# A change to a kernel

A Trainium2 kernel in raw Bass. Each change is traced through the code before it is run; then its result is given, and at the end why.

## The inputs

From the reference program:

~~~python
kernel_name = 'mk_gnn_ffn_d2_gnn_r8_13be2c'
~~~

The reference program's inputs, by name, type and shape:

~~~text
x: float32 [2500, 1024]
src: int32 [40000]
dst: int32 [40000]
edge_weight: float32 [40000]
L0_gnn_W: float32 [1024, 1024]
L0_ffn_ln1_g: float32 [1024]
L0_ffn_ln1_b: float32 [1024]
L0_ffn_w1: float32 [512, 1024]
L0_ffn_b1: float32 [512]
L0_ffn_ln2_g: float32 [512]
L0_ffn_ln2_b: float32 [512]
L0_ffn_w2: float32 [1024, 512]
L0_ffn_b2: float32 [1024]
L1_gnn_W: float32 [4, 1024, 256]
L1_gnn_a_l: float32 [4, 256]
L1_gnn_a_r: float32 [4, 256]
L1_ffn_router_w: float32 [1024, 8]
L1_ffn_router_b: float32 [8]
L1_ffn_sw1: float32 [1024, 256]
L1_ffn_sb1: float32 [256]
L1_ffn_sw2: float32 [256, 1024]
L1_ffn_sb2: float32 [1024]
L1_ffn_rw1: float32 [8, 1024, 256]
L1_ffn_rb1: float32 [8, 256]
L1_ffn_rw2: float32 [8, 256, 1024]
L1_ffn_rb2: float32 [8, 1024]
~~~

## The kernel

This version passes the check below. Parts that the changes do not touch are left out, as marked.

~~~python
from contextlib import ExitStack
import concourse.bass as bass
from concourse import mybir
F32 = mybir.dt.float32
F32R = mybir.dt.float32r
BF16 = mybir.dt.bfloat16
I32 = mybir.dt.int32
U32 = mybir.dt.uint32
ALU = mybir.AluOpType
ACT = mybir.ActivationFunctionType
AX = mybir.AxisListType
P = 128
N_NODES = 2500
N_EDGES = 40000
D = 1024
# ... lines 16 to 20 left out
NPAD = NT * P
EP, EC = 125, 320
GT = 2
NG = (N_EDGES + NT * (GT * P - 1)) // (GT * P)
# ... lines 25 to 28 left out
HEADS = 4
HF = D // HEADS
SLOPE = 0.2
BIG = 1e30
EXPERTS = 8
EH = 256
TOPK = 2
# ... lines 36 to 41 left out
class Steps:
    def __init__(self, eng, sem):
        self.eng, self.sem, self.n = eng, sem, 0
    def done(self, ins):
        ins.then_inc(self.sem, 1)
# ... lines 47 to 50 left out
def at_least(eng, sem, value):
    if not isinstance(value, int) or value > 0:
        eng.wait_ge(sem, value)
class Item:
# ... lines 55 to 57 left out
    def buf(self, count):
        return self.off % count
    def turn(self, count):
        return self.j * (self.unroll // count) + self.off // count
def in_steps(eng, count, unroll, body, steps=None, per_step=0, lead=1):
    turns = count // unroll
    assert turns * unroll == count
    def step(j, b, first, last):
        def item(lag):
            if (first and b < lag) or (last and b >= lag):
                return None
            return Item(j, unroll, b - lag)
        body(item, b)
    for j in range(lead):
        for b in range(unroll):
            step(j, b, j == 0, False)
    entry = steps.n if steps else 0
    with eng.Fori(lead, turns - 1) as j:
        if steps:
            steps.n = entry + (j - lead) * (unroll * per_step)
        for b in range(unroll):
            step(j, b, False, False)
    if steps:
        steps.n = entry + (turns - 1 - lead) * unroll * per_step
    for b in range(unroll):
        step(turns - 1, b, False, False)
    for b in range(unroll):
        step(turns, b, False, True)
# ... lines 86 to 117 left out
def projection_vector(nc, dve, r, st, x_of, x_wait, extra=None):
    v = nc.vector
    def body(item, b):
        it = item(0)
# ... lines 122 to 129 left out
        it = item(1)
# ... lines 131 to 137 left out
        it = item(0)
        if it:
# ... lines 140 to 142 left out
            v.scalar_tensor_tensor(out=r.nmr[:, k:k + 1], in0=r.mv[:, k, 0:1], scalar=-1.0,
                                   in1=r.rstd[:, k:k + 1], op0=ALU.mult, op1=ALU.mult).then_inc(r.rstd_ready, 1)
        it = item(3)
# ... lines 146 to 153 left out
def projection_scalar(nc, act, r, x_of, x_wait, eps):
    s = nc.scalar
    def body(item, b):
        it = item(0)
# ... lines 158 to 161 left out
        it = item(1)
# ... lines 163 to 168 left out
        it = item(0)
# ... lines 170 to 177 left out
        it = item(3)
        if it:
# ... lines 180 to 182 left out
            s.copy(r.zout[:, k, HALF:D], r.z[:, k, 1, :]).then_inc(r.out_a, 1)
# ... lines 184 to 192 left out
    def body(item, b):
        it = item(1)
        if it:
            k = it.buf(2)
            pe.wait_ge(r.xn_ready, it.i + 1)
            at_least(pe, r.lo_ready, it.i)
            for c in range(KD):
                tr = t.transpose(r.turned[:, c // 4, (c % 4) * P:(c % 4 + 1) * P],
                                 r.xn[:, k, c * P:(c + 1) * P], ident[:])
            tr.then_inc(r.turned_ready, 1)
        it = item(2)
        if it:
            k = it.buf(2)
            pe.wait_ge(r.lo_ready, it.i + 1)
            pe.wait_ge(r.hi_ready, it.i + 1)
            at_least(pe, r.out_v, it.i - 1)
            at_least(pe, r.out_a, it.i - 1)
            if extra:
                extra(it)
            for h in range(2):
                mm = split_products(t, r.z[:, k, h, :], lambda c: (r.hi[:, k, c, :], r.lo[:, k, c, :]),
                                    lambda c: (w_hi[:, c, h * HALF:(h + 1) * HALF], w_lo[:, c, h * HALF:(h + 1) * HALF]), KD)
            mm.then_inc(r.z_ready, 1)
# ... lines 216 to 222 left out
    def body(item, b):
        it = item(0)
        if it and load:
            load_rows(it)
        it = item(3)
        if it:
            k = it.buf(2)
            sp.wait_ge(r.out_v, it.i + 1)
            sp.wait_ge(r.out_a, it.i + 1)
            sp.dma_start(z_dram[bass.ds(it.i * P, P), :], r.zout[:, k, :]).then_inc(r.stored[k], 16)
# ... lines 233 to 239 left out
        earlier=sb("earlier", [P, P], BF16), ones=sb("ones", [P, P], BF16),
# ... lines 241 to 291 left out
def stage_sort_and_project(nc, g):
    with ExitStack() as ctx:
        a = Alloc(nc, ctx)
        sb, sem = a.sb, a.sem
        r = projection_tiles(a, "z0", True)
# ... lines 297 to 317 left out
        staged, merge_used = sem("staged"), sem("merge_used")
        scattered = [sem(f"scattered{k}") for k in range(LISTS)]
        merged_in = [sem(f"merged_in{k}") for k in range(LISTS)]
        scatter_pace, v_done = sem("scatter_pace"), sem("v_done")
# ... lines 322 to 352 left out
        def _(pool):
# ... lines 354 to 366 left out
            def scatter_columns(i):
                for half in range(2):
                    turn = i * 2 + half
                    cols = bass.ds(turn * LISTS, LISTS)
                    q.tensor_copy(staged_row[0:EP, half, :], row_i[0:EP, cols])
                    q.tensor_copy(staged_pay[0:EP, half, :, :], payload[0:EP, cols, :]).then_inc(staged, 1)
                    pool.wait_ge(staged, turn + 1)
# ... lines 374 to 401 left out
        def _(act):
            s = nc.scalar
            act.wait_ge(pool_ready, 3)
            for c in range(KD):
                act.wait_ge(raw_in[c % 2], 16 * (c // 2 + 1))
                s.copy(w_hi[:, c, :], raw[:, c % 2, :]).then_inc(w_split, 1)
            projection_scalar(nc, act, r, lambda it: r.x_ring[:, it.buf(2), :],
                              lambda e, it: e.wait_ge(r.x_in[it.buf(2)], (it.turn(2) + 1) * 16), g.eps)
            for m in range(8):
                act.wait_ge(quant_turned, m + 1)
                if m < 4:
                    out = g.t1[:, :, m * P:(m + 1) * P]
                    src = r.turned[:].rearrange("p h (c n) -> p (h c) n", n=P)
                else:
                    out = g.t2[:, :, (m - 4) * 2 * P:(m - 3) * 2 * P].rearrange("p c (a n) -> p a c n", a=2)
                    src = r.turned[:].rearrange("p a (c n) -> p a c n", n=P)
                s.copy(out, src).then_inc(quant_kept, 1)
        @block.vector
        def _(dve):
# ... lines 421 to 447 left out
            projection_vector(nc, dve, r, st, lambda it: r.x_ring[:, it.buf(2), :],
                              lambda e, it: e.wait_ge(r.x_in[it.buf(2)], (it.turn(2) + 1) * 16))
# ... lines 450 to 458 left out
            st.link(v.tensor_scalar(g.unit[:], o.counts[:, 0, 0:2], 1.0 / (HID * D), 1e-5, ALU.mult, ALU.max))
            st.link(v.reciprocal(g.scale[:], g.unit[:]))
            for m in range(8):
# ... lines 462 to 464 left out
                v.tensor_scalar(cut[:], raw[:, n % 2, :], sc, -0.5, ALU.mult, ALU.is_lt)
                if m:
                    dve.wait_ge(quant_turned, m)
                v.tensor_scalar(quant[:], raw[:, n % 2, :], sc, 0.5, ALU.mult, ALU.is_gt).then_inc(raw_used, 1)
# ... lines 469 to 472 left out
            for c in range(KD):
                n = KD + 16 + c
                arrived(n)
                for side in range(2):
                    ins = v.tensor_tensor(att_prod[:], raw[:, n % 2, :], att[:, side, :], ALU.mult)
                    if side:
                        ins.then_inc(raw_used, 1)
                        dve.wait_ge(raw_used, n + 1)
                    else:
                        st.link(ins)
                    st.link(v.tensor_reduce(att_w[:, c, side * HEADS:(side + 1) * HEADS],
                                            att_prod[:].rearrange("p (h f) -> p h f", h=HEADS), AX.X, ALU.add))
            st.link(v.tensor_copy(g.att_hi[:], att_w[:]))
            st.link(v.tensor_tensor(g.att_lo[:], att_w[:], g.att_hi[:].bitcast(F32), ALU.subtract))
            dve.wait_ge(merged_in[0], 16)
            total = merged[:, 0].rearrange("p t k -> p (t k)")
            for k in range(1, LISTS):
                dve.wait_ge(merged_in[k], 16)
                v.tensor_tensor(total, total, merged[:, (0, 1, 2, 1)[k]].rearrange("p t k -> p (t k)"),
                                ALU.add).then_inc(merge_used, 1)
                dve.wait_ge(merge_used, k)
# ... lines 494 to 512 stand in the diff
                slot = it.buf(4) * GT + q
                pool.indirect_dma_start(
                    out=r.rows[:, slot, :], out_offset=None, in_=table,
                    in_offset=bass.IndirectOffsetOnAxis(ap=r.staged[:, it.buf(4), q:q + 1], axis=0),
                ).then_inc(r.gathered[slot], 16)
    in_steps(pool, NG, 4, body)
def stage_first_graph(nc, g):
    with ExitStack() as ctx:
        a = Alloc(nc, ctx)
        r = Named(
            rows=a.sb("g0_rows", [P, 4 * GT, D]), staged=a.sb("g0_staged", [P, 4, GT], I32),
            gathered=[a.sem(f"g0_gathered{k}") for k in range(4 * GT)],
            **{s: a.sem(f"g0_{s}") for s in ("staged_ready", "multiplied", "pace")})
        share = a.sb("g0_share", [P, 4, P])
        goes = a.sb("g0_goes", [P, 4, P], F32R)
        scaled_hi, scaled_lo = a.sb("g0_scaled_hi", [P, 2, D], F32R), a.sb("g0_scaled_lo", [P, 2, D], F32R)
        sums = a.psum("g0_sums", [P, 4, 2, HALF])
        pads_ready, x_in = a.sem("g0_pads_ready"), [a.sem("g0_x_in0"), a.sem("g0_x_in1")]
        share_ready, added, scaled_ready, split_ready = (
            a.sem(f"g0_{n}") for n in ("share_ready", "added", "scaled_ready", "split_ready"))
        x_flat = g.x_all[:].rearrange("p t d -> p (t d)")
        block = ctx.enter_context(nc.Block())
        @block.sync
        def _(sp):
            full = (NT - 1) * P
            sp.dma_start(g.x_all[:, 0:NT - 1, :], g.x[0:full, :].rearrange("(t p) d -> p t d", p=P)).then_inc(x_in[0], 16)
            sp.wait_ge(pads_ready, 1)
            sp.dma_start(g.x_all[0:LAST, NT - 1, :], g.x[full:N_NODES, :]).then_inc(x_in[1], 16)
# ... lines 541 to 556 stand in the diff
                    act.wait_ge(r.gathered[k * GT + 1], (it.turn(4) + 1) * 16)
                    at_least(act, r.multiplied, it.i - 1)
                    act.sem_inc(r.pace, 1)
                    s.activation(scaled_hi[:, m, :], r.rows[:, k * GT + 1, :], ACT.Copy,
                                 scale=g.weight[:, bass.ds(it.i * GT + 1, 1)]).then_inc(scaled_ready, 1)
            in_steps(act, NG, 4, body, lead=2)
        @block.tensor
        def _(pe):
            def body(item, b):
                it = item(3)
                if it:
                    k, m = it.buf(4), it.buf(2)
                    pe.wait_ge(share_ready, it.i + 1)
                    at_least(pe, added, it.i - 3)
                    pe.wait_ge(r.gathered[k * GT], (it.turn(4) + 1) * 16)
                    for h in range(2):
                        nc.tensor.matmul(sums[:, k, h, :], share[:, k, :],
                                         r.rows[:, k * GT, h * HALF:(h + 1) * HALF], start=True, stop=False)
                    pe.wait_ge(split_ready, it.i + 1)
                    for h in range(2):
                        for n, part in enumerate((scaled_hi, scaled_lo)):
                            mm = nc.tensor.matmul(sums[:, k, h, :], goes[:, k, :],
                                                  part[:, m, h * HALF:(h + 1) * HALF], start=False, stop=n == 1)
                    mm.then_inc(r.multiplied, 1)
            in_steps(pe, NG, 4, body, lead=2)
        @block.vector
        def _(dve):
# ... lines 584 to 586 left out
            def body(item, b):
                it = item(2)
                if it:
                    k, m = it.buf(4), it.buf(2)
                    dve.wait_ge(scaled_ready, it.i + 1)
                    at_least(dve, r.multiplied, it.i - 1)
                    dve.sem_inc(r.pace, 1)
                    v.scalar_tensor_tensor(out=scaled_lo[:, m, :], in0=r.rows[:, k * GT + 1, :],
                                           scalar=g.weight[:, bass.ds(it.i * GT + 1, 1)],
                                           in1=scaled_hi[:, m, :].bitcast(F32), op0=ALU.mult,
                                           op1=ALU.subtract).then_inc(split_ready, 1)
                it = item(4)
                if it:
                    tile = dve.value_load(g.ntile[0:1, bass.ds(it.i, 1)], min_val=0, max_val=NT - 1)
                    to = x_flat[:, bass.ds(tile * D, D)]
                    dve.wait_ge(r.multiplied, it.i + 1)
                    at_least(dve, added, it.i)
                    v.tensor_tensor(to, to, sums[:, it.buf(4)].rearrange("p h n -> p (h n)"), ALU.add).then_inc(added, 1)
                it = item(0)
                if it:
# ... lines 607 to 611 left out
                    v.tensor_scalar(goes[:, k, :], g.iota1[:], g.place[:, bass.ds(it.i * GT + 1, 1)], None,
                                    ALU.is_equal).then_inc(share_ready, 1)
            in_steps(dve, NG, 4, body, lead=2)
def stage_first_ffn(nc, g):
    with ExitStack() as ctx:
# ... lines 617 to 635 left out
        (small_in, weights_ready, mv_ready, std_ready, rstd_ready, rows_ready, turned_ready, cols_ready, split_ready,
         h1_ready, pre_ready, hidden_ready, mv2_ready, std2_ready, rows2_ready, turned2_ready, cols2_ready,
         split2_ready, h2_ready, shifted, x_ready, stored, v_done, pace) = (sem(n) for n in (
# ... lines 639 to 652 left out
            def body(item, b):
                it = item(4)
                if it:
                    sp.wait_ge(x_ready, it.i + 1)
                    sp.dma_start(g.x2[bass.ds(it.i * P, P), :], x_tile(it)).then_inc(stored, 16)
# ... lines 658 to 664 left out
            def body(item, b):
                it = item(0)
                if it:
                    pool.wait_ge(rows_ready, it.i + 1)
                    pool.sem_inc(pace, 1)
                    nc.gpsimd.tensor_tensor(x_tile(it), x_tile(it), b2[:], ALU.add).then_inc(shifted, 1)
            in_steps(pool, NT, 4, body, lead=2)
        @block.tensor
        def _(pe):
            t = nc.tensor
            pe.wait_ge(weights_ready, 2)
            def body(item, b):
# ... lines 677 to 686 left out
                if it:
                    k = it.buf(2)
                    pe.wait_ge(split_ready, it.i + 1)
# ... lines 690 to 715 left out
        def _(act):
            s = nc.scalar
            s.copy(t1[:].rearrange("p c n -> p (c n)"), g.t1[:].rearrange("p c n -> p (c n)")).then_inc(weights_ready, 1)
            act.wait_ge(small_in, 96)
            def body(item, b):
# ... lines 721 to 731 left out
                if it:
                    act.wait_ge(turned_ready, it.i + 1)
                    at_least(act, split_ready, it.i)
                    for c in range(KD):
                        ins = s.activation(cols[:, c, :], turned[:, c // 4, (c % 4) * P:(c % 4 + 1) * P],
                                           ACT.Identity, bias=shift1[:, c:c + 1], scale=gain1[:, c:c + 1])
                    ins.then_inc(cols_ready, 1)
# ... lines 739 to 752 left out
                if it:
                    act.wait_ge(turned2_ready, it.i + 1)
                    at_least(act, split2_ready, it.i)
                    for c in range(KH):
                        ins = s.activation(cols2[:, c, :], turned2[:, c * P:(c + 1) * P], ACT.Identity,
                                           bias=shift2[:, c:c + 1], scale=gain2[:, c:c + 1])
                    ins.then_inc(cols2_ready, 1)
            in_steps(act, NT, 4, body, lead=2)
        @block.vector
        def _(dve):
# ... lines 763 to 766 left out
            def body(item, b):
# ... lines 768 to 783 left out
                if it:
# ... lines 785 to 788 left out
                    v.tensor_scalar(rows2[:], hidden[:, k, :], mv2[:, 0:1], rstd2[:, 0:1], ALU.subtract,
                                    ALU.mult).then_inc(rows2_ready, 1)
                it = item(0)
                if it:
# ... lines 793 to 795 left out
                    v.scalar_tensor_tensor(out=nmr[:, k:k + 1], in0=mv[:, k, 0:1], scalar=-1.0,
                                           in1=rstd[:, k:k + 1], op0=ALU.mult, op1=ALU.mult).then_inc(rstd_ready, 1)
                it = item(1)
                if it:
# ... lines 800 to 803 left out
                    v.tensor_tensor(lo[:, k], cols[:], hi[:, k].bitcast(F32), ALU.subtract).then_inc(split_ready, 1)
                it = item(2)
                if it:
# ... lines 807 to 809 left out
                    v.scalar_tensor_tensor(out=pre[:, k, :], in0=h1[:, k, :], scalar=g.unit[:, 0:1], in1=b1[:],
                                           op0=ALU.mult, op1=ALU.add).then_inc(pre_ready, 1)
# ... lines 812 to 826 left out
def stage_attention_projection(nc, g):
    with ExitStack() as ctx:
        a = Alloc(nc, ctx)
        r = projection_tiles(a, "z1", False)
# ... lines 831 to 834 left out
        raw_in, raw_used, w_split, el_stored, v_done = (a.sem(f"z1_{n}") for n in (
# ... lines 836 to 845 left out
        def _(sp):
            for c in range(KD):
                if c:
                    sp.wait_ge(raw_used, c)
                sp.dma_start(raw[:, 0, :].rearrange("p (h f) -> p h f", h=HEADS), w_rows[c]).then_inc(raw_in, 16)
            projection_sync(sp, r, None, g.z1, load=False)
            sp.wait_ge(scores_ready, NT)
            sp.dma_start(g.el.rearrange("(t p) h -> p t h", p=P), g.scores[:, :, 0:HEADS]).then_inc(el_stored, 16)
            sp.wait_ge(el_stored, 16)
        @block.scalar
        def _(act):
            for c in range(KD):
                act.wait_ge(raw_in, 16 * (c + 1))
                nc.scalar.copy(w_hi[:, c, :], raw[:, 0, :]).then_inc(w_split, 1)
# ... lines 860 to 870 left out
        def _(dve):
# ... lines 872 to 877 left out
            def extra(it):
                v.tensor_copy(g.scores[:].rearrange("p t h -> p (t h)")[:, bass.ds(it.i * 2 * HEADS, 2 * HEADS)],
                              scores[:, it.buf(2), 0:2 * HEADS]).then_inc(scores_ready, 1)
            projection_vector(nc, dve, r, st, x_of, x_wait, extra)
def stage_attention_max(nc, g):
    with ExitStack() as ctx:
        a = Alloc(nc, ctx)
        r = Named(
            rows=a.sb("m_rows", [P, 4 * GT, HEADS]), staged=a.sb("m_staged", [P, 4, GT], I32),
            gathered=[a.sem(f"m_gathered{k}") for k in range(4 * GT)],
            **{s: a.sem(f"m_{s}") for s in ("staged_ready", "multiplied", "pace")})
# ... lines 889 to 893 left out
        away_ready, masked_ready, turned_ready, v_done, zeroed = (
            a.sem(f"m_{n}") for n in ("away_ready", "masked_ready", "turned_ready", "v_done", "zeroed"))
# ... lines 896 to 899 left out
        def _(pool):
            def body(item, b):
                it = item(0)
                if it:
                    at_least(pool, r.multiplied, it.i - 3)
                    pool.wait_ge(r.staged_ready, it.i + 1)
                    pool.sem_inc(r.pace, 1)
                    for q in range(GT):
                        slot = it.buf(4) * GT + q
                        pool.indirect_dma_start(
                            out=r.rows[:, slot, :], out_offset=None, in_=g.el,
                            in_offset=bass.IndirectOffsetOnAxis(ap=r.staged[:, it.buf(4), q:q + 1], axis=0),
                        ).then_inc(r.gathered[slot], 16)
            in_steps(pool, NG, 4, body)
        @block.scalar
        def _(act):
            s = nc.scalar
            def body(item, b):
                it = item(0)
                if it:
                    for q in range(GT):
                        at_least(act, r.gathered[it.buf(4) * GT + q], it.turn(4) * 16)
                    s.copy(r.staged[:, it.buf(4), :], g.src[:, bass.ds(it.i * GT, GT)]).then_inc(r.staged_ready, 1)
                it = item(3)
                if it:
                    k, m = it.buf(4), it.buf(2)
                    for q in range(GT):
                        act.wait_ge(r.gathered[k * GT + q], (it.turn(4) + 1) * 16)
                    act.wait_ge(away_ready, it.i + 1)
                    at_least(act, turned_ready, it.i - 1)
                    for q in range(GT):
                        for h in range(HEADS):
                            ins = s.activation(masked[:, m, q, h, :], away[:, k, q, :], ACT.Identity,
                                               bias=r.rows[:, k * GT + q, h:h + 1])
                    ins.then_inc(masked_ready, 1)
                    act.sem_inc(r.pace, 1)
                    s.copy(el_flat[:, bass.ds(it.i * GT * HEADS, GT * HEADS)],
                           r.rows[:, k * GT:(k + 1) * GT, :].rearrange("p q h -> p (q h)")).then_inc(r.multiplied, 1)
# ... lines 938 to 940 left out
            def body(item, b):
                it = item(0)
                if it:
                    m = it.buf(2)
                    pe.wait_ge(masked_ready, it.i + 1)
                    at_least(pe, v_done, it.i * 2 - 2)
                    for h in range(HEADS):
                        for q in range(GT):
                            tr = nc.tensor.transpose(turned[:, m, h // 2, ((h % 2) * GT + q) * P:((h % 2) * GT + q + 1) * P],
                                                     masked[:, m, q, h, :], g.ident[:])
                    tr.then_inc(turned_ready, 1)
            in_steps(pe, NG, 4, body)
        @block.vector
        def _(dve):
            v = nc.vector
            st = Steps(dve, v_done)
# ... lines 957 to 959 left out
            def body(item, b):
                it = item(0)
                if it:
                    k = it.buf(4)
                    at_least(dve, masked_ready, it.i - 3)
                    for q in range(GT):
                        ins = v.tensor_scalar(away[:, k, q, :], g.iota1[:], g.place[:, bass.ds(it.i * GT + q, 1)], -BIG,
                                              ALU.not_equal, ALU.mult)
                    ins.then_inc(away_ready, 1)
                it = item(4)
                if it:
                    m = it.buf(2)
                    tile = dve.value_load(g.ntile[0:1, bass.ds(it.i, 1)], min_val=0, max_val=NT - 1)
                    to = by_flat[:, bass.ds(tile * HEADS, HEADS)]
                    dve.wait_ge(turned_ready, it.i + 1)
                    st.link(v.tensor_reduce(largest[:, m, :],
                                            turned[:, m].rearrange("p a (h n) -> p (a h) n", h=2), AX.X, ALU.max))
                    st.done(v.tensor_tensor(to, to, largest[:, m, :], ALU.max))
            in_steps(dve, NG, 4, body, st, 2)
            dve.wait_ge(v_done, st.n)
            er, shift = g.scores[:, :, HEADS:2 * HEADS], by_node[:]
            st.link(v.tensor_tensor(shift, shift, er, ALU.add))
            v.scalar_tensor_tensor(out=g.scores[:, :, 0:HEADS], in0=shift, scalar=SLOPE, in1=shift, op0=ALU.mult,
                                   op1=ALU.max)
def stage_second_graph(nc, g):
    with ExitStack() as ctx:
        a = Alloc(nc, ctx)
        r = Named(
            rows=a.sb("g1_rows", [P, 4 * GT, D]), staged=a.sb("g1_staged", [P, 4, GT], I32),
            gathered=[a.sem(f"g1_gathered{k}") for k in range(4 * GT)],
            **{s: a.sem(f"g1_{s}") for s in ("staged_ready", "multiplied", "pace")})
        goes = a.sb("g1_goes", [P, 4, GT, P], F32R)
        comes = a.sb("g1_comes", [P, 2, GT, P], F32R)
        ident = a.sb("g1_ident", [P, P], F32R)
        parts = a.sb("g1_parts", [P, NT, 2, 2 * HEADS], F32R)
        node = a.sb("g1_node", [P, 4, 2, 2 * HEADS], F32R)
        factor = a.sb("g1_factor", [P, 4, GT, HEADS])
        factor_hi, factor_lo = (a.sb(f"g1_factor_{n}", [P, 4, GT, HEADS], F32R) for n in ("hi", "lo"))
        score = a.sb("g1_score", [P, GT, HEADS])
        share = a.sb("g1_share", [P, 2, HEADS, P])
        scaled_hi, scaled_lo = a.sb("g1_scaled_hi", [P, 2, D], F32R), a.sb("g1_scaled_lo", [P, 2, D], F32R)
        turned = a.psum("g1_turned", [P, HALF])
        of_edge_bank = a.psum("g1_of_edge", [P, HALF])
# ... lines 1003 to 1012 stand in the diff
        parts_flat = parts[:].rearrange("p t a h -> p (t a h)")
# ... lines 1014 to 1020 stand in the diff
            act.wait_ge(parts_ready, 1)
            def body(item, b):
                it = item(1)
                if it:
                    m = it.buf(2)
                    act.wait_ge(turned_ready, it.i + 1)
                    at_least(act, of_edge_ready, it.i - 1)
                    s.copy(comes[:, m].rearrange("p q n -> p (q n)"),
                           turned[:, 0:GT * P]).then_inc(comes_ready, 1)
# ... lines 1030 to 1038 stand in the diff
                    s.copy(node[:, k].rearrange("p a h -> p (a h)"),
                           parts_flat[:, bass.ds(tile * 4 * HEADS, 4 * HEADS)]).then_inc(node_ready, 1)
                it = item(2)
                if it:
                    k, m = it.buf(4), it.buf(2)
                    act.wait_ge(r.gathered[k * GT + 1], (it.turn(4) + 1) * 16)
                    act.wait_ge(factor_ready, it.i + 1)
                    at_least(act, r.multiplied, it.i - 1)
                    for h in range(HEADS):
                        cols = slice(h * HF, (h + 1) * HF)
# ... lines 1049 to 1058 stand in the diff
                    act.wait_ge(score_ready, it.i + 1)
                    at_least(act, r.multiplied, it.i - 3)
                    s.activation(factor[:, k].rearrange("p q h -> p (q h)"), score[:].rearrange("p q h -> p (q h)"),
                                 ACT.Exp).then_inc(factor_ready, 1)
                    act.wait_ge(factor_ready, it.i + 1)
                    s.copy(factor_hi[:, k].rearrange("p q h -> p (q h)"),
                           factor[:, k].rearrange("p q h -> p (q h)")).then_inc(factor_hi_ready, 1)
            in_steps(act, NG, 4, body, lead=2)
        @block.tensor
        def _(pe):
            t = nc.tensor
            pe.wait_ge(parts_ready, 1)
            def body(item, b):
                it = item(3)
                if it:
                    k, m = it.buf(4), it.buf(2)
                    pe.wait_ge(split_ready, it.i + 1)
                    at_least(pe, added, it.i - 1)
                    for c in range(2):
                        for n, part in enumerate((scaled_hi, scaled_lo)):
                            t.matmul(sums[:, m, c, :], goes[:, k, 1, :], part[:, m, c * HALF:(c + 1) * HALF],
                                     start=n == 0, stop=False)
                it = item(1)
                if it:
                    m = it.buf(2)
                    pe.wait_ge(comes_ready, it.i + 1)
                    pe.wait_ge(node_ready, it.i + 1)
                    at_least(pe, score_ready, it.i)
                    for q in range(GT):
                        for n in range(2):
                            mm = t.matmul(of_edge[:, q, :], comes[:, m, q, :], node[:, it.buf(4), n, :],
                                          start=n == 0, stop=n == 1)
                    mm.then_inc(of_edge_ready, 1)
# ... lines 1092 to 1098 stand in the diff
                                 r.rows[:, k * GT, h * HF:(h + 1) * HF], start=False, stop=h % 2 == 1)
                    pe.wait_ge(factor_split, it.i + 1)
                    for q in range(GT):
                        for n, part in enumerate((factor_hi, factor_lo)):
                            mm = t.matmul(totals[:, m, 0:HEADS], goes[:, k, q, :], part[:, k, q, :],
                                          start=q == 0 and n == 0, stop=q == GT - 1 and n == 1)
                    mm.then_inc(r.multiplied, 1)
                it = item(0)
                if it:
                    pe.wait_ge(goes_ready, it.i + 1)
                    at_least(pe, comes_ready, it.i)
                    for q in range(GT):
                        tr = t.matmul(turned[:, q * P:(q + 1) * P], goes[:, it.buf(4), q, :], ident[:],
                                      start=True, stop=True)
                    tr.then_inc(turned_ready, 1)
            in_steps(pe, NG, 4, body, lead=2)
        @block.vector
        def _(dve):
            v = nc.vector
            st = Steps(dve, v_done)
# ... lines 1119 to 1122 left out
            def body(item, b):
                it = item(0)
                if it:
                    k = it.buf(4)
                    at_least(dve, r.multiplied, it.i - 3)
                    for q in range(GT):
                        ins = v.tensor_scalar(goes[:, k, q, :], g.iota1[:], g.place[:, bass.ds(it.i * GT + q, 1)], None,
                                              ALU.is_equal)
                    ins.then_inc(goes_ready, 1)
                it = item(4)
                if it:
                    m = it.buf(2)
                    tile = dve.value_load(g.ntile[0:1, bass.ds(it.i, 1)], min_val=0, max_val=NT - 1)
                    to, tot = flat[:, bass.ds(tile * D, D)], totals_flat[:, bass.ds(tile * HEADS, HEADS)]
                    dve.wait_ge(r.multiplied, it.i + 1)
                    at_least(dve, added, it.i)
                    v.tensor_tensor(tot, tot, totals[:, m, 0:HEADS], ALU.add)
                    v.tensor_tensor(to, to, sums[:, m].rearrange("p h n -> p (h n)"), ALU.add).then_inc(added, 1)
                it = item(1)
                if it:
                    flat_score = score[:].rearrange("p q h -> p (q h)")
                    dve.wait_ge(of_edge_ready, it.i + 1)
                    at_least(dve, factor_ready, it.i)
                    st.link(v.tensor_tensor(score[:], g.edge_el[:, bass.ds(it.i * GT, GT), :],
                                            of_edge[:, :, HEADS:2 * HEADS], ALU.add))
                    st.link(v.scalar_tensor_tensor(out=flat_score, in0=flat_score, scalar=SLOPE, in1=flat_score,
                                                   op0=ALU.mult, op1=ALU.max))
                    st.link(v.tensor_tensor(score[:], score[:], of_edge[:, :, 0:HEADS], ALU.subtract))
                    v.tensor_scalar(flat_score, flat_score, 0.0, None, ALU.min).then_inc(score_ready, 1)
                it = item(2)
                if it:
                    k, m = it.buf(4), it.buf(2)
                    dve.wait_ge(factor_hi_ready, it.i + 1)
                    v.tensor_tensor(factor_lo[:, k].rearrange("p q h -> p (q h)"),
# ... lines 1157 to 1162 stand in the diff
                        ins = v.scalar_tensor_tensor(out=scaled_lo[:, m, cols], in0=r.rows[:, k * GT + 1, cols],
                                                     scalar=factor[:, k, 1, h:h + 1],
                                                     in1=scaled_hi[:, m, cols].bitcast(F32), op0=ALU.mult,
                                                     op1=ALU.subtract)
                    ins.then_inc(split_ready, 1)
            in_steps(dve, NG, 4, body, st, 3, lead=2)
def split_vector(v, low, whole, high, ready):
    v.tensor_tensor(low, whole, high.bitcast(F32), ALU.subtract).then_inc(ready, 1)
def expert_hidden(t, out, w_hi, w_lo, x_hi, x_lo):
# ... lines 1172 to 1183 left out
def stage_shared_expert(nc, g):
    with ExitStack() as ctx:
# ... lines 1186 to 1198 left out
        inverse = sb("inverse", [P, NT * HEADS])
# ... lines 1200 to 1205 left out
        names = ("small_in raw_in w_high w_low v_done mv_ready std_ready rstd_ready rows_ready turned_ready hi_ready "
                 "lo_ready hidden_ready act_ready split_ready y_ready y_added logit_ready logit_kept x3_ready "
# ... lines 1208 to 1226 left out
            def body(item, b):
                it = item(0)
                if it:
                    k = it.buf(2)
                    at_least(sp, m.x3_ready, (it.i - 1) * GT)
                    sp.dma_start(x2[:, k], g.x2[bass.ds(it.i * GT * P, GT * P), :].rearrange(
                        "(q p) d -> p q d", p=P)).then_inc(x2_in[k], 16)
                    sp.wait_ge(m.rows_ready, (it.i + 1) * GT)
                    sp.dma_start(g.xn3[bass.ds(it.i * GT * P, GT * P), :].rearrange("(q p) d -> p q d", p=P),
                                 rows[:, k]).then_inc(rows_out[k], 16)
                it = item(2)
                if it:
                    sp.wait_ge(m.y_added, (it.i + 1) * GT)
                    sp.dma_start(g.x4[bass.ds(it.i * GT * P, GT * P), :].rearrange("(q p) d -> p q d", p=P),
                                 flat[:, bass.ds(it.i * GT * D, GT * D)].rearrange("p (q d) -> p q d", q=GT)).then_inc(x_out, 16)
# ... lines 1242 to 1248 left out
            def body(item, b):
                it = item(1)
                if it:
                    for q in range(GT):
                        pool.wait_ge(m.rows_ready, it.i * GT + q + 1)
                        pool.sem_inc(m.pace, 1)
                        nc.gpsimd.tensor_tensor(x_tile(it, q), x_tile(it, q), bias2[:], ALU.add).then_inc(m.shifted, 1)
            in_steps(pool, NT // GT, 2, body, lead=2)
        @block.tensor
        def _(pe):
            t = nc.tensor
            pe.wait_ge(m.w_low, 3)
            def body(item, b):
                for q in range(GT):
# ... lines 1263 to 1272 left out
                    if it:
                        n = it.i * GT + q
                        pe.wait_ge(m.split_ready, it.i + 1)
# ... lines 1276 to 1292 left out
        def _(act):
            s = nc.scalar
            for k, high in enumerate((w1_hi, w2_hi)):
                act.wait_ge(raw_in[k], 16)
                s.copy(high[:].rearrange("p a b -> p (a b)"), raw[:, k, :]).then_inc(m.w_high, 1)
            act.wait_ge(m.small_in, 64)
            s.copy(rw_hi[:], rw[:]).then_inc(m.w_high, 1)
            act.wait_ge(m.w_low, 2)
            def high(it, q):
# ... lines 1302 to 1304 left out
                s.copy(hi[:, :, q * P:(q + 1) * P], turned[:].rearrange("p h (c n) -> p (h c) n", n=P)).then_inc(m.hi_ready, 1)
            def body(item, b):
# ... lines 1307 to 1324 left out
                if it:
                    act.wait_ge(m.hidden_ready, it.i + 1)
                    at_least(act, m.split_ready, it.i)
                    for c in range(2):
                        cols = slice(c * GT * P, (c + 1) * GT * P)
                        ins = s.activation(act_out[:, cols], hidden[:, cols], ACT.Gelu, bias=bias1[:, c:c + 1])
                    ins.then_inc(m.act_ready, 1)
            in_steps(act, NT // GT, 2, body, lead=2)
        @block.vector
        def _(dve):
# ... lines 1335 to 1351 left out
            def body(item, b):
                for q in range(GT):
# ... lines 1354 to 1356 left out
                    if it:
                        k = it.buf(2)
                        x = x_tile(it, q)
                        if q == 0:
                            dve.wait_ge(x2_in[k], (it.turn(2) + 1) * 16)
                            at_least(dve, m.rows_ready, (it.i - 1) * GT)
                        for h in range(HEADS):
                            cols = slice(h * HF, (h + 1) * HF)
                            x_h = flat[:, bass.ds((it.i * GT + q) * D + h * HF, HF)]
                            ins = v.scalar_tensor_tensor(out=x_h, in0=x_h,
                                                         scalar=inverse[:, bass.ds((it.i * GT + q) * HEADS + h, 1)],
                                                         in1=x2[:, k, q, cols], op0=ALU.mult, op1=ALU.add)
                        ins.then_inc(m.x3_ready, 1)
# ... lines 1370 to 1383 left out
                if it:
                    k = it.buf(2)
                    for q in range(GT):
                        dve.wait_ge(m.std_ready, it.i * GT + q + 1)
                        st.link(v.reciprocal(rstd[:, k, q:q + 1], std[:, k, q:q + 1]))
                        v.scalar_tensor_tensor(out=nmr[:, k, q:q + 1], in0=mv[:, k, q, 0:1], scalar=-1.0,
                                               in1=rstd[:, k, q:q + 1], op0=ALU.mult, op1=ALU.mult).then_inc(m.rstd_ready, 1)
                it = item(1)
                if it:
# ... lines 1393 to 1398 left out
                    for q in range(GT):
                        ins = v.tensor_tensor(logits_flat[:, bass.ds((it.i * GT + q) * EXPERTS, EXPERTS)],
                                              logit[:, q * EXPERTS:(q + 1) * EXPERTS], router_b[:], ALU.add)
                    ins.then_inc(m.logit_kept, 1)
            in_steps(dve, NT // GT, 2, body, st, 2 * GT + GT + 1, lead=2)
def stage_route(nc, g):
    with ExitStack() as ctx:
# ... lines 1406 to 1418 left out
        ready, v_done, shifted, exps, pair_ready, pair_used = (
            a.sem(f"r_{n}") for n in ("ready", "v_done", "shifted", "exps", "pair_ready", "pair_used"))
# ... lines 1421 to 1503 left out
def stage_experts(nc, g):
    with ExitStack() as ctx:
# ... lines 1506 to 1511 left out
        rows, staged = sb("rows", [P, 2, GT, D]), sb("staged", [P, 2, GT], I32)
# ... lines 1513 to 1521 left out
        gathered = [[a.sem(f"e_gathered{k}{q}") for q in range(GT)] for k in range(2)]
# ... lines 1523 to 1530 left out
            def body(item, b):
                it = item(0)
                if it:
                    k = it.buf(2)
                    e = sp.value_load(g.expert[0:1, bass.ds(it.i, 1)], min_val=0, max_val=EXPERTS - 1)
                    at_least(sp, m.raw1_used, it.i)
                    sp.dma_start(raw1[:].rearrange("p (c f) -> p c f", c=KD),
                                 g.rw1.rearrange("e (c p) f -> p (e c) f", p=P)[:, bass.ds(e * KD, KD), :]).then_inc(m.raw1_in, 16)
                    at_least(sp, m.raw2_used, it.i)
                    sp.dma_start(raw2[:].rearrange("p (m n) -> p m n", m=2),
                                 g.rw2.rearrange("e (m p) n -> p (e m) n", p=P)[:, bass.ds(e * 2, 2), :]).then_inc(m.raw2_in, 16)
                    at_least(sp, m.y_kept, (it.i - 1) * GT)
                    sp.dma_start(bias2[:, k, :], g.rb2.rearrange("e d -> (e d)")[bass.ds(e * D, D)].partition_broadcast(P)).then_inc(bias2_in[k], 16)
                it = item(2)
                if it:
                    k = it.buf(2)
                    sp.wait_ge(m.y_kept, (it.i + 1) * GT)
                    sp.dma_start(g.y[bass.ds(it.i * GT * P, GT * P), :].rearrange("(q p) d -> p q d", p=P),
                                 y_out[:, k]).then_inc(y_stored[k], 16)
# ... lines 1550 to 1553 left out
        def _(pool):
            def body(item, b):
                it = item(0)
                if it:
                    k = it.buf(2)
                    at_least(pool, m.turned_ready, (it.i - 1) * GT)
                    pool.wait_ge(m.staged_ready, it.i + 1)
                    pool.sem_inc(m.pace, 1)
                    for q in range(GT):
                        pool.indirect_dma_start(
                            out=rows[:, k, q, :], out_offset=None, in_=g.xn3,
                            in_offset=bass.IndirectOffsetOnAxis(ap=staged[:, k, q:q + 1], axis=0),
                        ).then_inc(gathered[k][q], 16)
            in_steps(pool, PG, 2, body, lead=2)
        @block.tensor
        def _(pe):
            t = nc.tensor
            def body(item, b):
                for q in range(GT):
                    it = item(1)
                    if it:
                        k = it.buf(2)
                        n = it.i * GT + q
                        pe.wait_ge(gathered[k][q], (it.turn(2) + 1) * 16)
# ... lines 1578 to 1583 left out
                    if it:
                        k = it.buf(2)
                        pe.wait_ge(m.split_ready, it.i + 1)
# ... lines 1587 to 1598 left out
        def _(act):
            s = nc.scalar
            act.wait_ge(m.small_in, 32)
            def body(item, b):
                it = item(0)
                if it:
# ... lines 1605 to 1608 left out
                    s.copy(staged[:, k, :], g.sorted_token[:, bass.ds(it.i * GT, GT)]).then_inc(m.staged_ready, 1)
# ... lines 1610 to 1617 left out
                if it:
# ... lines 1619 to 1621 left out
                    s.copy(w1_hi[:, k].rearrange("p c f -> p (c f)"), raw1[:]).then_inc(m.w1_high, 1)
                    act.wait_ge(m.raw2_in, (it.i + 1) * 16)
                    at_least(act, m.y_ready, (it.i - 1) * GT)
                    s.copy(w2_hi[:, k].rearrange("p m n -> p (m n)"), raw2[:]).then_inc(m.w2_high, 1)
                it = item(1)
                if it:
# ... lines 1628 to 1630 left out
                    s.copy(bias1[:, k, :], all_bias1[:, bass.ds(e * 2, 2)]).then_inc(m.bias1_ready, 1)
# ... lines 1632 to 1634 left out
                    for c in range(2):
                        cols = slice(c * GT * P, (c + 1) * GT * P)
                        ins = s.activation(act_out[:, cols], hidden[:, cols], ACT.Gelu, bias=bias1[:, k, c:c + 1])
                    ins.then_inc(m.act_ready, 1)
            in_steps(act, PG, 2, body, lead=2)
        @block.vector
        def _(dve):
            v = nc.vector
            st = Steps(dve, m.v_done)
            def body(item, b):
                for q in range(GT):
# ... lines 1646 to 1652 left out
                    if it:
                        k = it.buf(2)
                        dve.wait_ge(m.y_ready, it.i * GT + q + 1)
                        if q == 0:
                            dve.wait_ge(bias2_in[k], (it.turn(2) + 1) * 16)
# ... lines 1658 to 1679 left out
def stage_combine(nc, g):
    with ExitStack() as ctx:
        a = Alloc(nc, ctx)
        x4, ys = a.sb("c_x4", [P, 4, D]), a.sb("c_ys", [P, 4, TOPK, D])
        staged = a.sb("c_staged", [P, 4, TOPK], I32)
        x_in, out_done = [a.sem(f"c_x_in{k}") for k in range(4)], [a.sem(f"c_out_done{k}") for k in range(4)]
        gathered = [[a.sem(f"c_gathered{k}{q}") for q in range(TOPK)] for k in range(4)]
        staged_ready, added, v_done, pace = (a.sem(f"c_{n}") for n in ("staged_ready", "added", "v_done", "pace"))
# ... lines 1688 to 1690 left out
        def _(sp):
            def body(item, b):
                it = item(0)
                if it:
                    k = it.buf(4)
                    at_least(sp, out_done[k], it.turn(4) * 16)
                    sp.dma_start(x4[:, k, :], g.x4[bass.ds(it.i * P, P), :]).then_inc(x_in[k], 16)
                it = item(3)
                if it:
                    k = it.buf(4)
                    n = LAST if isinstance(it.i, int) and it.i == NT - 1 else P
                    sp.wait_ge(added, it.i + 1)
                    sp.dma_start(g.out[bass.ds(it.i * P, n), :], x4[0:n, k, :]).then_inc(out_done[k], 16)
# ... lines 1704 to 1707 left out
        def _(act):
            def body(item, b):
                it = item(0)
                if it:
                    k = it.buf(4)
                    for q in range(TOPK):
                        at_least(act, gathered[k][q], it.turn(4) * 16)
                    act.sem_inc(pace, 1)
                    nc.scalar.copy(staged[:, k, :], places[:, :, bass.ds(it.i, 1)].rearrange("p k t -> p (k t)")).then_inc(staged_ready, 1)
            in_steps(act, NT, 4, body)
        @block.gpsimd
        def _(pool):
            def body(item, b):
                it = item(0)
                if it:
                    k = it.buf(4)
                    at_least(pool, added, it.i - 3)
                    pool.wait_ge(staged_ready, it.i + 1)
                    pool.sem_inc(pace, 1)
                    for q in range(TOPK):
                        pool.indirect_dma_start(
                            out=ys[:, k, q, :], out_offset=None, in_=g.y,
                            in_offset=bass.IndirectOffsetOnAxis(ap=staged[:, k, q:q + 1], axis=0),
                        ).then_inc(gathered[k][q], 16)
            in_steps(pool, NT, 4, body)
        @block.vector
        def _(dve):
            v = nc.vector
            st = Steps(dve, v_done)
            def body(item, b):
                it = item(0)
                if it:
                    k = it.buf(4)
                    dve.wait_ge(x_in[k], (it.turn(4) + 1) * 16)
                    for q in range(TOPK):
                        dve.wait_ge(gathered[k][q], (it.turn(4) + 1) * 16)
                        ins = v.scalar_tensor_tensor(out=x4[:, k, :], in0=ys[:, k, q, :],
                                                     scalar=g.top_prob[:, q, bass.ds(it.i, 1)], in1=x4[:, k, :],
                                                     op0=ALU.mult, op1=ALU.add)
                        if q == 0:
                            st.link(ins)
                    ins.then_inc(added, 1)
            in_steps(dve, NT, 4, body, st, 1)
def build(nc, x, src, dst, edge_weight, W0, ln1_g, ln1_b, w1, b1, ln2_g, ln2_b, w2, b2, W1, a_l, a_r,
# ... lines 1752 to 1754 left out
    g = Named(
# ... lines 1756 to 1759 left out
        z0=scratch("z0_rows", [NPAD, D]), z1=scratch("z1_rows", [NPAD, D]), el=scratch("el_rows", [NPAD, 4]),
# ... lines 1761 to 1767 left out
        g.src = a.sb("edge_src", [P, NE], I32)
# ... lines 1769 to 1818 left out
~~~

## The check

Each version is built for the chip and then run in the instruction-level simulator with its race detector on. The run must end, and the outputs must be finite and agree with the reference within bounds. A version can fail by a data race, a semaphore race, a deadlock, NaN or inf, wrong values, a read of memory that it has not written, or a refusal by the build. The simulator fills memory that was never written with NaN and refuses most reads of bytes that still belong to an earlier tile. The race detector takes semaphore waits and drains, with what follows from them, as order. Queue order serves between TensorE's matmuls and transposes, except in the row-tile case below; on another engine it does not order a compute instruction's write after an earlier compute instruction's read, whatever the distance. It also counts as data races, when nothing orders them, two engines on one PSUM bank and 32-partition quadrant, reads included; two matmuls from different row tiles of one tiling mode into one bank and quadrant; and two Pool instructions in which different Q7 cores both read or both write the same 16 partitions, the cores being counted from each operand's start partition. A wait on an engine's compute instruction covers its earlier compute instructions. Most reads of SBUF or PSUM bytes last written under another tensor's name are refused, padding included.

## Change 1, to the kernel above

~~~diff
--- before.py
+++ after.py
@@ -494,19 +494,12 @@
             v.tensor_copy(g.src[:], merged[:, 0, :, 0])
             v.tensor_copy(g.place[:], merged[:, 0, :, 1])
             v.tensor_copy(g.weight[:], merged[:, 0, :, 2])
-def gather_groups_scalar(nc, act, g, r):
-    def body(item, b):
-        it = item(0)
-        if it:
-            for q in range(GT):
-                at_least(act, r.gathered[it.buf(4) * GT + q], it.turn(4) * 16)
-            nc.scalar.copy(r.staged[:, it.buf(4), :], g.src[:, bass.ds(it.i * GT, GT)]).then_inc(r.staged_ready, 1)
-    in_steps(act, NG, 4, body)
-def gather_groups_pool(nc, pool, r, table):
+def gather_groups(nc, pool, r, g, table):
     def body(item, b):
         it = item(0)
         if it:
             at_least(pool, r.multiplied, it.i - 3)
+            nc.gpsimd.tensor_copy(r.staged[:, it.buf(4), :], g.src[:, bass.ds(it.i * GT, GT)]).then_inc(r.staged_ready, 1)
             pool.wait_ge(r.staged_ready, it.i + 1)
             pool.sem_inc(r.pace, 1)
             for q in range(GT):
@@ -541,16 +534,12 @@
         @block.gpsimd
         def _(pool):
             nc.gpsimd.memset(g.x_all[LAST // 32 * 32:P, NT - 1, :], 0.0).then_inc(pads_ready, 1)
-            gather_groups_pool(nc, pool, r, g.z0)
+            pool.wait_ge(pads_ready, 1)
+            gather_groups(nc, pool, r, g, g.z0)
         @block.scalar
         def _(act):
             s = nc.scalar
             def body(item, b):
-                it = item(0)
-                if it:
-                    for q in range(GT):
-                        at_least(act, r.gathered[it.buf(4) * GT + q], it.turn(4) * 16)
-                    s.copy(r.staged[:, it.buf(4), :], g.src[:, bass.ds(it.i * GT, GT)]).then_inc(r.staged_ready, 1)
                 it = item(2)
                 if it:
                     k, m = it.buf(4), it.buf(2)
@@ -1003,10 +992,10 @@
         of_edge = of_edge_bank[:, 0:GT * 2 * HEADS].rearrange("p (q h) -> p q h", q=GT)
         sums, totals = a.psum("g1_sums", [P, 2, 2, HALF]), a.psum("g1_totals", [P, 2, HALF])
         (parts_ready, goes_ready, turned_ready, comes_ready, node_ready, of_edge_ready, score_ready, factor_ready,
-         factor_hi_ready, factor_split, share_ready, scaled_ready, split_ready, added, v_done) = (
+         factor_hi_ready, factor_split, share_v, share_a, scaled_ready, split_ready, added, v_done) = (
             a.sem(f"g1_{n}") for n in (
                 "parts_ready", "goes_ready", "turned_ready", "comes_ready", "node_ready", "of_edge_ready",
-                "score_ready", "factor_ready", "factor_hi_ready", "factor_split", "share_ready", "scaled_ready",
+                "score_ready", "factor_ready", "factor_hi_ready", "factor_split", "share_v", "share_a", "scaled_ready",
                 "split_ready", "added", "v_done"))
         flat = g.x_all[:].rearrange("p t d -> p (t d)")
         totals_flat = g.sums[:].rearrange("p t h -> p (t h)")
@@ -1014,7 +1003,7 @@
         block = ctx.enter_context(nc.Block())
         @block.gpsimd
         def _(pool):
-            gather_groups_pool(nc, pool, r, g.z1)
+            gather_groups(nc, pool, r, g, g.z1)
         @block.scalar
         def _(act):
             s = nc.scalar
@@ -1030,9 +1019,6 @@
                 it = item(0)
                 if it:
                     k = it.buf(4)
-                    for q in range(GT):
-                        at_least(act, r.gathered[k * GT + q], it.turn(4) * 16)
-                    s.copy(r.staged[:, k, :], g.src[:, bass.ds(it.i * GT, GT)]).then_inc(r.staged_ready, 1)
                     at_least(act, of_edge_ready, it.i - 3)
                     act.sem_inc(r.pace, 1)
                     tile = act.value_load(g.ntile[0:1, bass.ds(it.i, 1)], min_val=0, max_val=NT - 1)
@@ -1049,10 +1035,10 @@
                         ins = s.activation(scaled_hi[:, m, cols], r.rows[:, k * GT + 1, cols], ACT.Copy,
                                            scale=factor[:, k, 1, h:h + 1])
                     ins.then_inc(scaled_ready, 1)
-                    for h in range(HEADS):
+                    for h in range(2, HEADS):
                         ins = s.activation(share[:, m, h, :], goes[:, k, 0, :].bitcast(F32), ACT.Copy,
                                            scale=factor[:, k, 0, h:h + 1])
-                    ins.then_inc(share_ready, 1)
+                    ins.then_inc(share_a, 1)
                 it = item(1)
                 if it:
                     k = it.buf(4)
@@ -1092,7 +1078,8 @@
                 it = item(3)
                 if it:
                     k, m = it.buf(4), it.buf(2)
-                    pe.wait_ge(share_ready, it.i + 1)
+                    pe.wait_ge(share_v, it.i + 1)
+                    pe.wait_ge(share_a, it.i + 1)
                     pe.wait_ge(r.gathered[k * GT], (it.turn(4) + 1) * 16)
                     for h in range(HEADS):
                         t.matmul(sums[:, m, h // 2, h % 2 * HF:(h % 2 + 1) * HF], share[:, m, h, :],
@@ -1157,6 +1144,10 @@
                                     factor[:, k].rearrange("p q h -> p (q h)"),
                                     factor_hi[:, k].bitcast(F32).rearrange("p q h -> p (q h)"),
                                     ALU.subtract).then_inc(factor_split, 1)
+                    at_least(dve, r.multiplied, it.i - 1)
+                    v.tensor_tensor(share[:, m, 0:2], goes[:, k, 0, :].bitcast(F32).unsqueeze(1).to_broadcast([P, 2, P]),
+                                    factor[:, k, 0, 0:2].unsqueeze(2).to_broadcast([P, 2, P]),
+                                    ALU.mult).then_inc(share_v, 1)
                     dve.wait_ge(scaled_ready, it.i + 1)
                     for h in range(HEADS):
                         cols = slice(h * HF, (h + 1) * HF)
~~~

### Trace

1. The diff, hunk by hunk.
 - `gather_groups_scalar` goes. `gather_groups_pool` becomes `gather_groups`, where Pool itself writes `r.staged[:, buf(4), :]` from `g.src` and increments `staged_ready`.
 - First graph: Pool waits `pads_ready` >= 1 after its memset, then calls `gather_groups`. ScalarE loses its `item(0)` block with two `gathered` waits and the copy.
 - Second graph: semaphore `share_ready` becomes `share_v` and `share_a`. Pool calls the new helper, and ScalarE loses two `gathered` waits and the copy.
 - ScalarE writes `share` heads 2 and 3 and increments `share_a`. TensorE waits on both semaphores.
 - VectorE gains a `multiplied` wait and one `tensor_tensor` into `share[:, m, 0:2]`, incrementing `share_v`.

2. May Pool overwrite `staged[k]` while an older gather still reads its indices? The removed ScalarE waits covered this. Item 4 (slot 0) now waits `multiplied >= 1`, so item 0 has been multiplied. In the first graph TensorE waited `gathered[0] >= 16` for item 0, and `split_ready >= 1`. VectorE produced that after `scaled_ready >= 1`, and ScalarE produced `scaled_ready` after `gathered[1] >= 16`. Both gathers had therefore landed. Item 9 (slot 1) waits for 6, which is item 5, the previous user of slot 1. The same spacing holds in the last trip, item NG-1 waiting NG-4. Items 0 to 3 have values of at most 0 and first use of each slot, so no wait is needed.

3. The same question in the second graph. TensorE's item i waits `gathered[k*GT]`, and before that `split_ready >= i+1`. VectorE's `scaled_lo` follows `scaled_ready`, which follows ScalarE's wait on `gathered[k*GT+1]`. The last totals matmul carries `multiplied`, so both gathers and all row reads lie before it. The gather into `rows` at i+4 is covered by the same chain, including its write over an earlier DMA's write.

4. Does Pool's own copy become visible to its gather? The copy increments `staged_ready`, and `pool.wait_ge(r.staged_ready, it.i + 1)` precedes the DMA. Counts run 1, 2, ..., NG, one per item from one engine. The Trainium skill's GPSIMD page says consecutive Pool instructions do not synchronise the Q7 cores, and a wait on completion is what closes that. Here it stands between copy and DMA.

5. Do the memset and the first copy clash between Q7 cores? N_NODES 2500 with 128-row tiles gives 19 full tiles, 2432 rows, and LAST 68. The memset starts at partition 64, so core 0, counted from the start partition, writes 64..79. The copy starts at partition 0, so core 4 writes 64..79. That would be a both-write pair under the check. The added `pool.wait_ge(pads_ready, 1)` separates them. `pads_ready` has one increment, and SP also waits for 1, so neither wait is ambiguous. The second graph has no memset on Pool in the printed block.

6. Who wrote `g.src` before Pool reads it? VectorE's `v.tensor_copy(g.src[:], ...)` in the earlier stage. The consumer moves from ScalarE to Pool, both in a later `nc.Block()`. The reader was already on another engine with no explicit semaphore, so the stage boundary is what orders it, and that boundary is not specific to ScalarE. Both tiles are I32 in SBUF, shape [128, 2] after slicing, with node indices below 2500: exact even through fp32. Pool touches no PSUM.

7. Did the removed ScalarE waits protect anything else? The node write keeps `of_edge_ready >= i-3`. `scaled_hi` keeps `multiplied >= i-1` and its current `gathered` wait. The removed ones protected only `staged`.

8. Are the share operands legal? `share[:, m, 0:2]` is [128, 2, 128] fp32. `goes[:, k, 0, :]` is [128, 128], broadcast to [128, 2, 128] by step 0 in the middle. `factor[:, k, 0, 0:2]` becomes [128, 2, 1] and is broadcast over the last dimension. Both are SBUF and start at partition 0, so the quadrant hang described for VectorE does not arise. Head h gets goes times factor h, the same fp32 product as before. ScalarE's loop covers 2 and 3, so all four heads are written.

9. Is the VectorE read of `goes` after its own write fenced? The Vector page says a same-engine read-after-write needs a semaphore. There is no direct `goes_ready` wait. The chain is `goes_ready` to TensorE `turned_ready`, ScalarE `comes_ready`, TensorE `of_edge_ready`, VectorE `score_ready`, ScalarE `factor_ready` and `factor_hi_ready`, then VectorE `wait_ge(factor_hi_ready, i+1)`. The fence exists transitively. The same last wait covers `factor`, whose Exp completed before `factor_hi` was made.

10. Are later overwrites held? `share[m]` is reused at i+2: VectorE waits `multiplied >= i+1`, so item i's share matmuls are complete. For item 2 that is 1, for item 3 it is 2. `goes[k]` at i+4 waits `multiplied >= i+1`, and TensorE waited `share_v >= i+1` and `share_a >= i+1` first, so both readers are finished. ScalarE's new `factor[k]` at i+4 waits the same value. Writes of heads 0..1 and 2..3 are disjoint bytes.

11. Can the new wait deadlock? In step s VectorE handles item s-4 before item s-2 and waits `multiplied >= s-3`. The added wait, for item s-2, is also s-3. At s=4 both are 1; at s=20 both are 17. At s=2 and 3 the values -1 and 0 emit no wait. In the tail it again repeats the `item(4)` value. ScalarE's order of work gains no wait, and Pool's helper waits on what it already waited on. The added instruction does not use `st`, so `per_step` 3 still counts three links.

12. TensorE waits `share_v` and `share_a`, each raised once per item by one engine; ScalarE's last increment covers head 2 as well as head 3. The name lists both gain the pair in the same position, so unpacking keeps its order. No SBUF tile is added.

13. The riskiest new access is VectorE's read of self-written `goes`, closed by `dve.wait_ge(factor_hi_ready, it.i + 1)` through the chain in step 9. The staged overwrite is closed by `at_least(pool, r.multiplied, it.i - 3)`, and the core clash by `pads_ready`. No fault remains on the printed lines, so the version is expected to pass.

Verdict before the run: it passes the check (chance of passing: 90 in 100).

### Result

The version passed the check.

## Why change 1 passed

A near version failed with a data race:

~~~text
RaceCondition: Serialization hazard (Pool instruction with Q7 core 0 writing SBUF partitions 64-79 then Pool instruction with Q7 core 4 writing SBUF partitions 64-79): the earlier instruction is Pool instruction #498 and engine Pool is only synchronized with Pool instructions through #497 when the current instruction issues; two Q7 cores both reading, or both writing, the same 16 SBUF partitions at the same time can corrupt data and hang the Pool engine (seen on trn2 hardware). Make the Pool engine wait for the earlier instruction's completion before it issues the current one.
Earlier instruction:
[cut]
~~~

From that version to this one:

~~~diff
--- before.py
+++ after.py
@@ -535,4 +535,5 @@
         def _(pool):
             nc.gpsimd.memset(g.x_all[LAST // 32 * 32:P, NT - 1, :], 0.0).then_inc(pads_ready, 1)
+            pool.wait_ge(pads_ready, 1)
             gather_groups(nc, pool, r, g, g.z0)
         @block.scalar
~~~

The easiest place to break was Pool's start of the first graph. `nc.gpsimd.memset(g.x_all[LAST // 32 * 32:P, NT - 1, :], 0.0)` begins at partition 64 (LAST 68), so its Q7 core 0 writes partitions 64-79. The new `nc.gpsimd.tensor_copy(r.staged[:, it.buf(4), :], ...)` begins at partition 0, so its core 4 writes 64-79 as well. The tiles differ, but the hazard goes by partitions.

The rule comes from the message: two Q7 cores both writing the same 16 partitions need a wait by Pool on the earlier instruction's completion. `pool.wait_ge(pads_ready, 1)` is that wait. The near version differs only by its absence. Its message names core 0 and then core 4, both writing 64-79, with #498 as the unfinished instruction. These are likely the memset and the first item's copy, since the text is cut before the operands.

Before the change ScalarE wrote `staged`, so this Pool pair did not exist. Reuse of `staged` stays safe: `at_least(pool, r.multiplied, it.i - 3)` implies that both old gathers landed, and `pool.wait_ge(r.staged_ready, it.i + 1)` orders each copy before its gathers.

On a chip. No chip run of this version is shown, and a pass in the simulator leaves that open.

The trace in hindsight. The forecast was right. Step 5 decided it: it placed both writes on 64..79, named cores 0 and 4, and closed the pair with `pads_ready`; the near run confirms this. Step 5 worked out 19 full tiles and LAST 68 from N_NODES and the 128-row tile, as the lines that define NT and LAST are left out; the message's partitions 64-79 agree. Step 6 rested on the stage boundary for `g.src` and on "node indices below 2500", whose preparation is left out. The pass settles, for the checker, the move of the `g.src` reader to Pool, the broadcast operands, and the transitive order behind VectorE's read of `goes`. On silicon these remain not run.

To carry over. When work moves onto Pool, compare its operands' start partitions with those of the neighbouring Pool instructions, even on unrelated tiles. If different Q7 cores would both write the same 16 partitions, look for a Pool wait on the earlier instruction's completion.
